# A change to a kernel

A Trainium2 kernel in raw Bass for eight cores. Each change is traced through the code before it is run; then its result is given, and at the end why.

## The inputs

From the reference program:

~~~python
kernel_name = 'mk_recurrent_d1_jaxref_1024_9f5075'
def setup_inputs(seed: int = 0):
    np.random.seed(seed)
    _w = jnp.asarray
    def _L0_attn_setup():
        import jax, jax.numpy as jnp
        import numpy as np
        DECAY_MIN = 0.9
        DECAY_MAX = 0.999
        def _reference_tuple_inner(x, Wq, Wk, Wv, Wo, bo, Wg, bg, decay_param):
            B, L, D = x.shape
            M = Wq.shape[1]
            decay = DECAY_MIN + jax.nn.sigmoid(decay_param) * (DECAY_MAX - DECAY_MIN)
            q = x @ Wq
            k = x @ Wk
            v = x @ Wv
            gates = jax.nn.sigmoid(x @ Wg + bg)[..., 0]
            S0 = jnp.zeros((B, M, M), x.dtype)
            def scan_fn(S, inp):
                q_t, k_t, v_t, g_t = inp
                gk = k_t * g_t[:, None]
                gv = v_t * g_t[:, None]
                S = decay * S + gk[:, :, None] * gv[:, None, :]
                out_t = jnp.einsum('bd,bde->be', q_t, S)
                return (S, out_t)
            S_final, outs = jax.lax.scan(scan_fn, S0, (q.transpose(1, 0, 2), k.transpose(1, 0, 2), v.transpose(1, 0, 2), gates.T))
            outs = outs.transpose(1, 0, 2)
            y = outs @ Wo + bo
            return (y, S_final)
        key = jax.random.key(seed)
        ks = jax.random.split(key, 6)
        B, L, D, M = (8, 4096, 1024, 64)
        s = 0.02
        return {'x': jax.random.normal(ks[0], (B, L, D), jnp.float32), 'Wq': jax.random.normal(ks[1], (D, M), jnp.float32) * s, 'Wk': jax.random.normal(ks[2], (D, M), jnp.float32) * s, 'Wv': jax.random.normal(ks[3], (D, M), jnp.float32) * s, 'Wo': jax.random.normal(ks[4], (M, D), jnp.float32) * s, 'bo': jnp.zeros((D,), jnp.float32), 'Wg': jax.random.normal(ks[5], (D, 1), jnp.float32) * s, 'bg': jnp.zeros((1,), jnp.float32), 'decay_param': jnp.full((1,), 0.5, jnp.float32)}
    _L0_attn_in = _L0_attn_setup()
    def _L0_ffn_setup():
        import jax, jax.numpy as jnp
        import numpy as np
        DIM = 1024
        HIDDEN = 3072
        SCALE = 1.0 / 127.0
        def _dequant(w_int, dtype):
            return w_int.astype(dtype) * jnp.asarray(SCALE, dtype)
        key = jax.random.key(seed)
        k_x, k_g, k_u, k_d = jax.random.split(key, 4)
        x = jax.random.normal(k_x, (4, 2048, DIM), dtype=jnp.float32)
        w_gate = jax.random.randint(k_g, (HIDDEN, DIM), -127, 128, dtype=jnp.int32)
        w_up = jax.random.randint(k_u, (HIDDEN, DIM), -127, 128, dtype=jnp.int32)
        w_down = jax.random.randint(k_d, (DIM, HIDDEN), -127, 128, dtype=jnp.int32)
        return {'x': x, 'w_gate': w_gate, 'w_up': w_up, 'w_down': w_down}
    _L0_ffn_in = _L0_ffn_setup()
    _d = {
        "L0_attn_x": _L0_attn_in["x"],
        "L0_attn_Wq": _L0_attn_in["Wq"],
        "L0_attn_Wk": _L0_attn_in["Wk"],
        "L0_attn_Wv": _L0_attn_in["Wv"],
        "L0_attn_Wo": _L0_attn_in["Wo"],
        "L0_attn_bo": _L0_attn_in["bo"],
        "L0_attn_Wg": _L0_attn_in["Wg"],
        "L0_attn_bg": _L0_attn_in["bg"],
        "L0_attn_decay_param": _L0_attn_in["decay_param"],
        "L0_ffn_w_gate": _L0_ffn_in["w_gate"],
        "L0_ffn_w_up": _L0_ffn_in["w_up"],
        "L0_ffn_w_down": _L0_ffn_in["w_down"],
    }
    _x0 = _d["L0_attn_x"]
    _d["L0_attn_x"] = jax.random.normal(jax.random.fold_in(jax.random.key(seed), 1), (4, 4096, 1024), dtype=_x0.dtype)
    del _x0
    return _d
~~~

## The kernel

This version passes the check below. Parts that the changes do not touch are left out, as marked.

~~~python
import numpy as np
import ml_dtypes
from contextlib import ExitStack
import concourse.bass as bass
import concourse.mybir as mybir
from concourse.bass_utils import run_bass_kernel_spmd
F32 = mybir.dt.float32
F16 = mybir.dt.float16
BF16 = mybir.dt.bfloat16
I32 = mybir.dt.int32
AF = mybir.ActivationFunctionType
OP = mybir.AluOpType
D = 1024
M = 64
H = 3072
N = 2048
NH = N // 2
NCH = N // 128
HCH = NCH // 2
NDC = D // 128
NHC = H // 128
WC = 194
NXS = 4
NGU = 5
NPAIR = NHC // 2
NCST = 64 + 192 + 4 + NCH + 2
QS = float(np.float32(1.0 / 127.0))
EPS = 1e-5
DECAY_MIN, DECAY_MAX = 0.9, 0.999
SIDE = ("tr", "cw", "kvg", "qkT", "px", "S0", "score", "recur")
PLAIN = [(0, 0), (1, 0), (0, 1), (1, 1)]
def stage_order():
    order = [("x_load", i) for i in range(NXS)]
    order += [("decay_0", 0), ("stats", 0), ("stats", 1), ("norm", 0), ("gu_load", 0),
              ("stats", 2), ("norm", 1), ("tr", 0), ("wa_load", 0),
              ("stats", 3), ("norm", 2), ("gu_load", 1), ("tr", 1), ("norm", 3),
              ("tr", 2), ("tr", 3), ("decay_1", 0)]
    order += [("x_load", i) for i in range(4, 8)]
    order += [("plain", 0), ("stats", 4), ("gu_load", 2), ("norm", 4), ("h", 0),
              ("stats", 5), ("gu_load", 3), ("norm", 5), ("stats", 6)]
    order += [("plain", 1), ("tr", 4), ("kvg", 0), ("norm", 6), ("h", 1), ("stats", 7),
              ("tr", 5), ("kvg", 1), ("norm", 7), ("tr", 6), ("kvg", 2),
              ("gu_load", 4), ("tr", 7), ("kvg", 3)]
    order += [("plain", 2), ("TS_0", 1), ("h", 2), ("kvg", 4), ("px_load", 0)]
    order += [("plain", 3), ("h", 3), ("TS_1", 1), ("kvg", 5), ("decay_2", 0)]
    slots = [[] for _ in range(4 * NPAIR)]
    slots[4] = [("kvg", 6), ("px_load", 1), ("cw", 0)]
    slots[5] = [("kvg", 7)]
    slots[7] = [("gates_0", 0)]
    slots[9] = [("gates_1", 0)]
    slots[12] = [("kvs_v", 0)]
    slots[16] = [("kvs_k", 0)]
    for i in range(16):
        slots[5 + 2 * i].append(("px_sq", i))
        slots[7 + 2 * i].append(("px", i))
        if i % 2 == 1 and i // 2 + 2 < 8:
            slots[7 + 2 * i].append(("px_load", i // 2 + 2))
    for c in range(HCH):
        slots[10 + 2 * c].append(("qkT", c))
    slots[38] += [("px_gates_0", 0)]
    slots[40] += [("px_gates_1", 0)]
    slots[41] += [("px_gates_2", 0)]
    slots[43] += [("S0", 0)]
    slots[44] += [("res_load", 0), ("res_load", 1)]
    for k in range(5):
        slots[43 + k] += [("score", k), ("mask", k)]
        if k > 0:
            slots[43 + k].append(("recur", k - 1))
    for pos in range(4, 4 * NPAIR):
        order.append(("win", pos))
        order += [("wd_load", n) for n in range(NHC) if 6 + n * 3 // 2 == pos]
        order += slots[pos]
    order += [("x_load", 8 + i) for i in range(NXS)]
    between = [[("recur", 4)], [("norm", 8), ("stats", 9), ("recur", 5), ("tr", 8)],
               [("norm", 10), ("x_load", 14), ("stats", 11), ("recur", 6), ("tr", 10)],
               [("norm", 12), ("stats", 13), ("recur", 7), ("tr", 12)],
               [("norm", 14), ("stats", 15), ("tr", 14), ("kvg", 9)],
               [("kvg", 11), ("kvg", 12), ("TS_0", 12)], [("kvg", 14), ("TS_1", 12)], [("qkT", 8)]]
    behind = [[("score", 5), ("mask", 5), ("stats", 8)],
              [("norm", 9), ("x_load", 12), ("x_load", 13), ("stats", 10), ("score", 6), ("mask", 6), ("tr", 9)],
              [("norm", 11), ("x_load", 15), ("stats", 12), ("score", 7), ("mask", 7), ("tr", 11)],
              [("norm", 13), ("stats", 14), ("tr", 13), ("kvg", 8)],
              [("norm", 15), ("tr", 15), ("kvg", 10)], [("kvg", 13)], [("kvg", 15)], [("qkT", 9)]]
    for i in range(HCH):
        if i >= 2:
            order.append(("res_load", i))
        order.append(("down_0", i))
        if i > 0:
            order.append(("final_1", i - 1))
        order += between[i] + [("down_1", i), ("final_0", i)] + behind[i]
    order.append(("final_1", HCH - 1))
    slots = [[] for _ in range(4 * NPAIR)]
    for c in range(2, HCH):
        slots[c].append(("qkT", 8 + c))
    slots[2].append(("gates_0", 1))
    slots[4].append(("gates_1", 1))
    slots[6].append(("kvs_v", 1))
    slots[7].append(("kvs_k", 1))
    for k in range(HCH):
        slots[12 + 3 * k] += [("score", 8 + k), ("mask", 8 + k)]
        slots[14 + 3 * k] += [("recur", 8 + k)]
    for pos in range(4 * NPAIR):
        order += [("win", 4 * NPAIR + pos)] + slots[pos]
    for i in range(HCH):
        order += [("res_load", 8 + i), ("down_0", 8 + i)]
        if i > 0:
            order.append(("final_1", 7 + i))
        order += [("down_1", 8 + i), ("final_0", 8 + i)]
    order.append(("final_1", 15))
    return order
def build_nc():
    nc = bass.Bass("TRN2", target_bir_lowering=False)
    xpfm = nc.dram_tensor("xpfm", [8, 128, NDC * 256], F32, kind="ExternalInput").ap()
    xtm = nc.dram_tensor("xtm", [N, D], F32, kind="ExternalInput").ap()
    wall = nc.dram_tensor("wall", [128, NDC * WC], F32, kind="ExternalInput").ap()
    wob = nc.dram_tensor("wob", [M + 1, D], F32, kind="ExternalInput").ap()
    wgu = nc.dram_tensor("wgu", [NHC, 128, 2048], I32, kind="ExternalInput").ap()
    wdt = nc.dram_tensor("wdt", [NHC, 128, 1024], I32, kind="ExternalInput").ap()
    cst = nc.dram_tensor("cst", [128, NCST], F32, kind="ExternalInput").ap()
    out = nc.dram_tensor("out", [N, D], F32, kind="ExternalOutput").ap()
    order = stage_order()
    with ExitStack() as stack:
        E_ = stack.enter_context
        sb = lambda name, shape, dt: E_(nc.sbuf_tensor(name, shape, dt))
        xnT = sb("xnT", [128, NDC * NH], F16)
        wd = sb("wd", [128, NHC * 1024], BF16)
        hT = sb("hT", [128, NHC * NH], BF16)
        gu = [sb(f"gu{i}", [128, 2048], F16) for i in range(NGU)]
        xs = [sb(f"xs{i}", [128, D], F32) for i in range(NXS)]
        xnt = [sb(f"xnt{i}", [128, D], F16) for i in range(2)]
        xpsq = [sb(f"xpsq{i}", [128, NDC * 128], BF16) for i in range(2)]
# ... lines 132 to 174 left out
        bank = [E_(nc.psum_tensor(f"bank{i}", [128, 512], F32)) for i in range(8)]
        W_A, W_B, W_D = bank[4:6], bank[0:2], bank[2:4]
        sem = lambda name: E_(nc.semaphore(name))
        ld_const = sem("ld_const")
        ld_wa = sem("ld_wa")
        ld_wo = sem("ld_wo")
        ld_x = [sem(f"ld_x{i}") for i in range(NXS)]
        ld_xp = [sem(f"ld_xp{i}") for i in range(2)]
        ld_gate = [sem(f"ld_gate{i}") for i in range(NGU)]
        ld_up = [sem(f"ld_up{i}") for i in range(NGU)]
        ld_wd = sem("ld_wd")
        ld_res = [sem(f"ld_res{i}") for i in range(2)]
# ... lines 187 to 200 left out
        pe_m4 = sem("pe_m4")
        pe_m5 = sem("pe_m5")
        pe_m6 = sem("pe_m6")
        pe_m7 = sem("pe_m7")
        pe_down = sem("pe_down")
        pe_wo = sem("pe_wo")
        act_norm = sem("act_norm")
        act_xnT = sem("act_xnT")
        act_qkT = sem("act_qkT")
# ... lines 210 to 234 left out
        dve_T = sem("dve_T")
        dve_S = sem("dve_S")
        dve_add = sem("dve_add")
        dve_h = sem("dve_h")
# ... lines 239 to 246 left out
        def xnT_by_act(i):
            return i % 4 == 0
        def xnT_done(i):
            if xnT_by_act(i):
                return act_xnT, sum(xnT_by_act(j) for j in range(i + 1))
            return dve_xnT, sum(not xnT_by_act(j) for j in range(i + 1))
        def read_out(stage, i):
            if stage == "tr":
                return xnT_done(i)
            sem_of = {"cw": dve_cw, "kvg": dve_kvg, "qkT": act_qkT, "px": dve_px, "S0": dve_S0,
                      "score": dve_mask, "recur": dve_state}
            return sem_of[stage], i + 1
        side_bank, side_free, at = {}, {}, [None, None]
        for n, unit in enumerate(u for u in order if u[0] in SIDE and not (u[0] == "tr" and u[1] < 4)):
            side_bank[unit] = bank[6 + n % 2]
            if at[n % 2]:
                side_free[unit] = read_out(*at[n % 2])
            at[n % 2] = unit
        for i in range(4):
            side_bank["tr", i] = bank[2 + i]
        def gu_loads(idx):
            return 16 * (idx // NGU + 1)
        def hcols(hc, n0, n):
            return slice(hc * NH + n0, hc * NH + n0 + n)
        block = stack.enter_context(nc.Block())
        @block.tensor
        def _(pe):
            def plain(k):
                hc, nh = PLAIN[k]
                buf = gu[hc % NGU]
                gate, up = bank[2 * (k % 3)], bank[2 * (k % 3) + 1]
                if nh == 0:
                    pe.wait_ge(ld_gate[hc % NGU], gu_loads(hc))
                if hc == 0:
                    pe.wait_ge(*xnT_done(nh * 4))
# ... lines 282 to 290 left out
                if nh == 0:
                    pe.wait_ge(ld_up[hc % NGU], gu_loads(hc))
                for dc in range(NDC):
                    mm = pe.matmul(out=up[:], lhsT=buf[:, 1024 + dc * 128:1024 + (dc + 1) * 128],
                                   rhs=xnT[:, dc * NH + nh * 512:dc * NH + nh * 512 + 512],
                                   start=(dc == 0), stop=(dc == NDC - 1))
                mm.then_inc(pe_up, 1)
            def product(out, weight, moving, start):
                for d in range(4):
                    mm = pe.matmul(out=out[:], lhsT=weight(d), rhs=moving(d), start=(start and d == 0),
                                   stop=(d == 3), skip_group_check=True)
                return mm
            def win(k):
                g, q = k // 4, k % 4
                w, half, first = g - 1, g // NPAIR, g in (1, NPAIR)
                buf = [gu[(2 * g + i) % NGU] for i in range(2)]
                A = lambda m, r, c: lambda d: buf[r - 1][:, m * 1024 + (4 * c - 4 + d) * 128:
                                                         m * 1024 + (4 * c - 3 + d) * 128]
                B = lambda r, c: lambda d: xnT[:, (4 * r - 4 + d) * NH + (c - 1) * 512:
                                               (4 * r - 4 + d) * NH + c * 512]
                S = lambda i, m: lambda d: S_w[i - 1][:, m * 512 + d * 128:m * 512 + (d + 1) * 128]
                T = lambda i: lambda d: T_w[i - 1][:, d * 512:(d + 1) * 512]
                if q == 0:
                    if first:
                        pe.wait_ge(ld_gate[2 * g % NGU], gu_loads(2 * g))
                        pe.wait_ge(ld_up[2 * g % NGU], gu_loads(2 * g))
                    if g == NPAIR:
                        pe.wait_ge(dve_sg, 15)
                    else:
                        pe.wait_ge(act_silu, 4 * g)
                    product(W_A[0], A(0, 1, 1), B(1, 1), True).then_inc(pe_m1, 1)
                    if first:
                        pe.wait_ge(dve_S, 4 * w + 1)
                    product(W_D[0], S(1, 0), T(1), True).then_inc(pe_m5, 1)
                    if g == NPAIR:
                        pe.wait_ge(dve_sg, 16)
                    else:
                        pe.wait_ge(dve_h, 4 * g)
                    product(W_A[1], A(1, 1, 1), B(1, 1), True).then_inc(pe_m1, 1)
                    product(W_D[1], S(1, 1), T(1), True).then_inc(pe_m5, 1)
                elif q == 1:
                    if first:
                        pe.wait_ge(dve_S, 4 * w + 2)
                    pe.wait_ge(act_seed, 4 * w + 1)
                    product(W_A[0], S(2, 0), T(2), False).then_inc(pe_m6, 1)
                    product(W_B[0], A(0, 1, 2), B(2, 1), False).then_inc(pe_m2, 1)
                    pe.wait_ge(act_seed, 4 * w + 3)
                    product(W_A[1], S(2, 1), T(2), False).then_inc(pe_m6, 1)
                    product(W_B[1], A(1, 1, 2), B(2, 1), False).then_inc(pe_m2, 1)
                elif q == 2:
                    if first:
                        pe.wait_ge(dve_S, 4 * w + 4)
                    pe.wait_ge(dve_add, 4 * w + 1)
                    product(W_A[0], S(3, 0), T(3), False).then_inc(pe_m7, 1)
                    product(W_D[0], S(4, 0), B(2, 2), False).then_inc(pe_m3, 1)
                    pe.wait_ge(dve_add, 4 * w + 2)
                    product(W_A[1], S(3, 1), T(3), False).then_inc(pe_m7, 1)
                else:
                    if first:
                        pe.wait_ge(dve_T, 4 * half + 4)
                    pe.wait_ge(dve_add, 4 * w + 3)
                    product(W_A[0], A(0, 2, 2), T(4), False).then_inc(pe_m4, 1)
                    product(W_D[1], S(4, 1), B(2, 2), False).then_inc(pe_m3, 1)
                    pe.wait_ge(dve_add, 4 * w + 4)
                    product(W_A[1], A(1, 2, 2), T(4), False).then_inc(pe_m4, 1)
            def down(i, dh):
                for hc in range(NHC):
                    if i % 8 == 0 and dh == 0 and hc == NHC - 2:
                        pe.wait_ge(dve_h, (i // 8 + 1) * 4 * NPAIR)
                    mm = pe.matmul(out=bank[2 * (i % 2) + dh][:],
                                   lhsT=hT[:, hcols(hc, (i % 8) * 128, 128)],
                                   rhs=wd[:, hc * 1024 + dh * 512:hc * 1024 + dh * 512 + 512],
                                   start=(hc == 0), stop=(hc == NHC - 1))
                mm.then_inc(pe_down, 1)
            def down_0(i):
                if i == 0:
                    pe.wait_ge(ld_wd, 16 * NHC)
                if i % 8 >= 2:
                    pe.wait_ge(act_final, 2 * (i - 2) + 2)
                down(i, 0)
            def down_1(i):
                if i == 0:
                    pe.wait_ge(ld_wo, 16)
                if i % 8 >= 1:
                    pe.wait_ge(dve_sg, 2 * i)
                pe.wait_ge(dve_state, i + 1)
                for dh in range(2):
                    mm = pe.matmul(out=bank[4 + dh][:], lhsT=outsa[:, (i % 8) * 128:(i % 8 + 1) * 128],
                                   rhs=wo[:, dh * 512:(dh + 1) * 512], start=True, stop=True)
                mm.then_inc(pe_wo, 1)
                down(i, 1)
            pe.wait_ge(ld_const, 16)
            for stage, i in order:
                ps = side_bank.get((stage, i))
                if (stage, i) in side_free:
                    pe.wait_ge(*side_free[stage, i])
                if stage == "tr":
                    pe.wait_ge(act_norm, i + 1)
                    for dc in range(NDC):
                        mm = pe.transpose(out=ps.bitcast(F16)[:, dc * 128:(dc + 1) * 128],
                                          in_=xnt[i % 2][:, dc * 128:(dc + 1) * 128],
                                          identity=id16)
                    mm.then_inc(pe_tr, 1)
                elif stage == "cw":
                    pe.wait_ge(ld_wa, 16)
                    for dc in range(NDC):
                        mm = pe.matmul(out=ps[:, 0:129], lhsT=mean_w,
                                       rhs=wa[:, dc * WC:dc * WC + 129],
                                       start=(dc == 0), stop=(dc == NDC - 1))
                    mm.then_inc(pe_cw, 1)
                elif stage == "kvg":
                    pe.wait_ge(*xnT_done(i))
                    for dc in range(NDC):
                        c0 = dc * NH + (i % 8) * 128
                        mm = pe.matmul(out=ps[:, 0:WC], lhsT=xnT[:, c0:c0 + 128],
                                       rhs=wa[:, dc * WC:(dc + 1) * WC],
                                       start=(dc == 0), stop=(dc == NDC - 1))
                    mm.then_inc(pe_kvg, 1)
                elif stage == "qkT":
                    c = i % 8
                    pe.wait_ge(dve_kvg, i + 1)
                    pe.transpose(out=ps.bitcast(BF16)[0:M, 0:128], in_=qtk[:, c * 64:(c + 1) * 64],
                                 identity=idb)
                    pe.transpose(out=ps.bitcast(BF16)[0:M, 128:256],
                                 in_=kv[:, c * 128:c * 128 + 64],
                                 identity=idb).then_inc(pe_qkT, 1)
                elif stage == "px":
                    t, c0 = i // 2, i % 2 * 1024
                    if i % 2 == 0:
                        pe.wait_ge(ld_xp[t % 2], 16 * (t // 2 + 1))
                    for dc in range(NDC):
                        pe.matmul(out=ps[:, 0:130], lhsT=xp[t % 2][:, c0 + dc * 128:c0 + (dc + 1) * 128],
# ... lines 423 to 443 left out
                elif stage == "recur":
# ... lines 445 to 448 left out
                    if i == 0:
                        pe.wait_ge(dve_S0, 1)
                    else:
                        pe.wait_ge(dve_state, i)
                    v_c = kvs[:, c * 128 + 64:(c + 1) * 128]
# ... lines 454 to 456 left out
                    pe.matmul(out=ps[0:M, 128:192], lhsT=kvs[:, c * 128:c * 128 + 64], rhs=v_c,
                              start=True, stop=True).then_inc(pe_recur, 1)
                elif stage == "plain":
                    plain(i)
                elif stage == "win":
                    win(i)
                elif stage == "down_0":
                    down_0(i)
                elif stage == "down_1":
                    down_1(i)
        @block.vector
        def _(v):
            def B_blk(r, c):
                return bass.AP(xnT, (4 * r - 4) * NH + (c - 1) * 512, [[NDC * NH, 128], [NH, 4], [1, 512]])
            def A_blk(g, r, c):
                return bass.AP(gu[(2 * g + r - 1) % NGU], (4 * c - 4) * 128,
                               [[2048, 128], [1024, 2], [1, 512]])
            def wait_weights(g, r):
                idx = 2 * g + r - 1
                v.wait_ge(ld_gate[idx % NGU], gu_loads(idx))
                v.wait_ge(ld_up[idx % NGU], gu_loads(idx))
            def S1(g):
                wait_weights(g, 2)
                v.tensor_tensor(out=S_w[0][:], in0=A_blk(g, 2, 1), in1=A_blk(g, 2, 2),
                                op=OP.add).then_inc(dve_S, 1)
            def S2(g):
                wait_weights(g, 1)
                v.wait_ge(dve_S, 4 * (g - 1) + 1)
                v.tensor_tensor(out=S_w[1][:], in0=S_w[0][:], in1=A_blk(g, 1, 1),
                                op=OP.subtract).then_inc(dve_S, 1)
            def S3(g):
                v.tensor_tensor(out=S_w[2][:], in0=A_blk(g, 1, 1), in1=A_blk(g, 2, 1),
                                op=OP.subtract).then_inc(dve_S, 1)
            def S4(g):
                v.wait_ge(dve_S, 4 * (g - 1) + 2)
                v.tensor_tensor(out=S_w[3][:], in0=A_blk(g, 1, 2), in1=S_w[1][:],
                                op=OP.subtract).then_inc(dve_S, 1)
            def h_of(g, r, c, up, silu):
                v.scalar_tensor_tensor(out=hT[:, hcols((2 * g + r - 1) % NHC, (c - 1) * 512, 512)],
                                       in0=up, scalar=QS, in1=silu, op0=OP.mult,
                                       op1=OP.mult).then_inc(dve_h, 1)
            v.memset(econst[:], float(np.exp(-1.0)))
            v.memset(outsa[M:M + 1, :], 1.0)
            v.memset(mhalf[:], -0.5).then_inc(dve_const, 1)
            for stage, i in order:
                ps = side_bank.get((stage, i))
                if stage == "stats":
                    v.wait_ge(ld_x[i % NXS], 16 * (i // NXS + 1))
                    v.bn_stats(out=bst[i % 2][:, 0:6], in_=xs[i % NXS][:, 0:512])
                    v.bn_stats(out=bst[i % 2][:, 6:12],
                               in_=xs[i % NXS][:, 512:1024]).then_inc(dve_bst, 1)
                    v.wait_ge(dve_bst, i + 1)
                    v.bn_aggr(out=mv[:, 2 * i:2 * i + 2], in_=bst[i % 2][:]).then_inc(dve_mv, 1)
                    v.wait_ge(dve_mv, i + 1)
                    v.tensor_scalar(out=ve[:, i:i + 1], in0=mv[:, 2 * i + 1:2 * i + 2], scalar1=EPS,
                                    scalar2=None, op0=OP.add).then_inc(dve_ve, 1)
                elif stage == "norm":
                    v.wait_ge(pool_rs, i + 1)
                    v.scalar_tensor_tensor(out=nb[:, i:i + 1], in0=mv[:, 2 * i:2 * i + 1], scalar=-1.0,
                                           in1=rs[:, i:i + 1], op0=OP.mult,
                                           op1=OP.mult).then_inc(dve_nb, 1)
                elif stage == "tr" and not xnT_by_act(i):
                    v.wait_ge(pe_tr, i + 1)
                    v.tensor_copy(out=bass.AP(xnT, (i % 8) * 128, [[NDC * NH, 128], [NH, NDC], [1, 128]]),
                                  in_=ps.bitcast(F16)[:]).then_inc(dve_xnT, 1)
                elif stage == "decay_1":
                    v.wait_ge(pool_dec, 1)
                    v.tensor_scalar(out=dtmp[1][:], in0=dtmp[0][:], scalar1=1.0, scalar2=None,
# ... lines 525 to 531 left out
                elif stage == "cw":
                    v.wait_ge(pe_cw, 1)
                    v.tensor_copy(out=cwn[:], in_=ps[:, 0:129]).then_inc(dve_cw, 1)
                elif stage == "kvg":
                    c = i % 8
                    if i == 0:
# ... lines 538 to 561 left out
                elif stage in ("kvs_v", "kvs_k"):
                    half_of = lambda t, c0: bass.AP(t, c0, [[HCH * 128, 128], [128, HCH], [1, 64]])
                    per_token = lambda t: bass.AP(t, 8 * i, [[NCH, 128], [1, HCH], [0, 64]])
                    if stage == "kvs_v":
                        v.wait_ge(dve_gate, 3 * i + 3)
                        v.tensor_tensor(out=half_of(kvs, 64), in0=half_of(kv, 64), in1=per_token(g8),
                                        op=OP.mult)
                    else:
                        v.tensor_tensor(out=half_of(kvs, 0), in0=half_of(kv, 0), in1=per_token(gw8),
                                        op=OP.mult).then_inc(dve_kvs, 1)
# ... lines 572 to 598 left out
                elif stage == "px_gates_1":
# ... lines 600 to 603 left out
                    v.tensor_scalar(out=t16[0][:], in0=t16[3][:], scalar1=bgb, scalar2=None,
                                    op0=OP.add).then_inc(dve_pzn, 1)
                elif stage == "px_gates_2":
                    v.wait_ge(pool_pe, 1)
                    v.wait_ge(pool_pw, 2)
# ... lines 609 to 651 left out
                elif stage == "TS_0":
# ... lines 653 to 657 left out
                    v.tensor_tensor(out=T_w[0], in0=B_blk(1, 2), in1=B_blk(1, 1),
                                    op=OP.subtract).then_inc(dve_T, 1)
                    S1(i)
                    v.wait_ge(dve_T, 4 * half + 1)
                    v.tensor_tensor(out=T_w[1], in0=B_blk(2, 2), in1=T_w[0],
                                    op=OP.subtract).then_inc(dve_T, 1)
                    S2(i)
                elif stage == "TS_1":
                    half = i // NPAIR
                    v.tensor_tensor(out=T_w[2], in0=B_blk(2, 2), in1=B_blk(1, 2),
                                    op=OP.subtract).then_inc(dve_T, 1)
                    S3(i)
                    S4(i)
                    v.wait_ge(dve_T, 4 * half + 2)
                    v.tensor_tensor(out=T_w[3], in0=B_blk(2, 1), in1=T_w[1],
                                    op=OP.subtract).then_inc(dve_T, 1)
                elif stage == "win":
                    g, q = i // 4, i % 4
                    w = g - 1
                    following = g % NPAIR != NPAIR - 1
                    if q == 1:
                        if following:
                            v.wait_ge(pe_m5, 2 * w + 2)
                            S1(g + 1)
                        for m in range(2):
                            v.wait_ge(act_seed, 4 * w + 2 * m + 2)
                            v.wait_ge(pe_m6, 2 * w + m + 1)
                            v.tensor_tensor(out=W_D[m][:], in0=W_A[m][:], in1=m5[m][:],
                                            op=OP.add).then_inc(dve_add, 1)
                        if following:
                            S2(g + 1)
                        v.wait_ge(act_silu, 4 * g + 1)
                        v.wait_ge(pe_m2, 2 * w + 2)
                        h_of(g, 1, 1, W_B[1][:], sg[0])
                    elif q == 2:
                        for m in range(2):
                            v.wait_ge(pe_m7, 2 * w + m + 1)
                            v.tensor_tensor(out=m5[m][:], in0=W_A[m][:], in1=m5[m][:],
                                            op=OP.add).then_inc(dve_add, 1)
                        if following:
                            S3(g + 1)
                    elif q == 3:
                        v.wait_ge(act_silu, 4 * g + 2)
                        v.wait_ge(dve_add, 4 * w + 4)
                        h_of(g, 2, 2, m5[1][:], sg[1])
                        v.wait_ge(act_silu, 4 * g + 3)
                        v.wait_ge(pe_m3, 2 * w + 2)
                        h_of(g, 1, 2, W_D[1][:], sg[2])
                        v.wait_ge(act_silu, 4 * g + 4)
                        v.wait_ge(pe_m4, 2 * w + 2)
                        h_of(g, 2, 1, W_A[1][:], sg[0])
                        if following:
                            S4(g + 1)
                elif stage in ("final_0", "final_1"):
                    dh = int(stage == "final_1")
                    cols = slice(dh * 512, (dh + 1) * 512)
                    v.wait_ge(act_final, 2 * i + dh + 1)
                    if dh == 0:
                        v.wait_ge(pe_wo, i + 1)
                        v.wait_ge(ld_res[i % 2], 16 * (i // 2 + 1))
                    v.tensor_tensor(out=gf[:, cols], in0=gf[:, cols], in1=bank[4 + dh][:],
                                    op=OP.mult).then_inc(dve_sg, 1)
                    v.wait_ge(dve_sg, 2 * i + dh + 1)
                    v.tensor_tensor(out=xr[i % 2][:, cols], in0=gf[:, cols],
                                    in1=xr[i % 2][:, cols], op=OP.add).then_inc(dve_res, 1)
        @block.scalar
        def _(s):
            s.dma_start(out=con[:], in_=cst).then_inc(ld_const, 16)
            s.wait_ge(dve_const, 1)
            s.activation(out=tscr[:], in_=mhalf[:], func=AF.Silu)
            for stage, i in order:
                ps = side_bank.get((stage, i))
                if stage == "norm":
                    s.wait_ge(dve_nb, i + 1)
                    if i >= 2:
                        s.wait_ge(pe_tr, i - 1)
                    s.activation(out=xnt[i % 2][:], in_=xs[i % NXS][:], func=AF.Identity,
                                 scale=rs[:, i:i + 1], bias=nb[:, i:i + 1]).then_inc(act_norm, 1)
                elif stage == "tr" and xnT_by_act(i):
                    s.wait_ge(pe_tr, i + 1)
                    s.activation(out=bass.AP(xnT, (i % 8) * 128, [[NDC * NH, 128], [NH, NDC], [1, 128]]),
# ... lines 739 to 744 left out
                elif stage == "px_sq":
# ... lines 746 to 750 left out
                    s.activation(out=xpsq[i % 2][:], in_=xp[t % 2][:, i % 2 * 1024:i % 2 * 1024 + 1024],
                                 func=AF.Square).then_inc(act_pxsq, 1)
                elif stage == "plain":
                    s.wait_ge(pe_gate, i + 1)
                    if i >= 2:
# ... lines 756 to 758 left out
                elif stage == "win":
                    g, q = i // 4, i % 4
                    w = g - 1
                    if q == 0:
                        for m in range(2):
                            s.wait_ge(pe_m1, 2 * w + m + 1)
                            s.activation(out=W_B[m][:], in_=W_A[m][:],
                                         func=AF.Copy).then_inc(act_seed, 1)
                            s.wait_ge(pe_m5, 2 * w + m + 1)
                            s.activation(out=m5[m][:], in_=W_D[m][:],
                                         func=AF.Copy).then_inc(act_seed, 1)
# ... lines 770 to 773 left out
                    elif q == 2:
# ... lines 775 to 778 left out
                        s.activation(out=sg[2], in_=W_D[0][:], func=AF.Silu,
                                     scale=QS).then_inc(act_silu, 1)
                    else:
                        s.wait_ge(pe_m4, 2 * w + 1)
                        s.activation(out=sg[0], in_=W_A[0][:], func=AF.Silu,
                                     scale=QS).then_inc(act_silu, 1)
                elif stage in ("final_0", "final_1"):
                    dh = int(stage == "final_1")
                    s.wait_ge(pe_down, 2 * i + dh + 1)
                    if i >= 1:
                        s.wait_ge(dve_res, 2 * i + dh - 1)
                    s.activation(out=gf[:, dh * 512:(dh + 1) * 512],
                                 in_=bank[2 * (i % 2) + dh][:], func=AF.Silu,
                                 scale=QS).then_inc(act_final, 1)
        @block.gpsimd
        def _(g):
            def load_gu(idx):
                buf, hc = gu[idx % NGU], idx % NHC
                g.dma_start(out=buf[:, 0:1024],
                            in_=wgu[hc][:, 0:1024]).then_inc(ld_gate[idx % NGU], 16)
                g.dma_start(out=buf[:, 1024:2048],
                            in_=wgu[hc][:, 1024:2048]).then_inc(ld_up[idx % NGU], 16)
            for stage, i in order:
                if stage == "gu_load":
                    load_gu(i)
                elif stage == "wa_load":
                    g.dma_start(out=wa[:], in_=wall).then_inc(ld_wa, 16)
                elif stage == "decay_0":
                    g.wait_ge(ld_const, 16)
                    g.wait_ge(dve_const, 1)
                    g.tensor_tensor(out=dtmp[0][:], in0=econst[:], in1=decb,
                                    op=OP.pow).then_inc(pool_dec, 1)
                elif stage == "decay_1":
                    g.wait_ge(dve_dcy, 3)
                    g.tensor_tensor(out=pw[:, 0:4], in0=bass.AP(dcy, 0, [[1, 128], [0, 4]]),
                                    in1=pexp[:, 0:4], op=OP.pow).then_inc(pool_pw, 1)
                elif stage == "decay_2":
                    g.tensor_tensor(out=pw[:, 4:4 + NCH], in0=bass.AP(dcy, 0, [[1, 128], [0, NCH]]),
                                    in1=pexp[:, 4:4 + NCH], op=OP.pow).then_inc(pool_pw, 1)
                elif stage == "stats":
                    g.wait_ge(dve_ve, i + 1)
                    g.tensor_tensor(out=rs[:, i:i + 1], in0=ve[:, i:i + 1], in1=mhalf[:],
                                    op=OP.pow).then_inc(pool_rs, 1)
                elif stage == "gates_0":
                    g.wait_ge(dve_zn, i + 1)
# ... lines 824 to 839 left out
                elif stage == "wd_load":
                    if i == 0:
                        g.dma_start(out=wo[:], in_=wob).then_inc(ld_wo, 16)
                    g.dma_start(out=wd[:, i * 1024:(i + 1) * 1024], in_=wdt[i]).then_inc(ld_wd, 16)
                elif stage == "plain" and i >= 2:
                    g.wait_ge(pe_up, i + 1)
                    load_gu(i + 3)
                elif stage == "win":
                    pair, w = i // 4, i // 4 - 1
                    if i % 4 == 1 and 2 * pair + 5 < 2 * NHC:
                        g.wait_ge(pe_m2, 2 * w + 2)
                        g.wait_ge(dve_S, 4 * w + 4)
                        load_gu(2 * pair + 5)
                    elif i % 4 == 3 and 2 * pair + 6 < 2 * NHC:
                        g.wait_ge(pe_m4, 2 * w + 2)
                        load_gu(2 * pair + 6)
        @block.sync
        def _(y):
            for stage, i in order:
                if stage == "x_load":
                    if 8 <= i < 12:
                        y.wait_ge((pe_m5, pe_m6, pe_m7, pe_m4)[i - 8], 2 * (NPAIR - 1))
                    elif i >= NXS:
                        y.wait_ge(act_norm, 4 if i < 8 else i - NXS + 1)
                    y.dma_start(out=xs[i % NXS][:],
                                in_=xtm[i * 128:(i + 1) * 128, :]).then_inc(ld_x[i % NXS], 16)
                elif stage == "res_load":
                    if i == 0:
                        y.wait_ge(pe_px, NCH)
                        y.wait_ge(act_pxsq, NCH)
                    if i >= 2:
                        y.wait_ge(st_out[i % 2], 32 * (i // 2))
                    y.dma_start(out=xr[i % 2][:],
                                in_=xtm[i * 128:(i + 1) * 128, :]).then_inc(ld_res[i % 2], 16)
                elif stage in ("final_0", "final_1"):
                    dh = int(stage == "final_1")
                    cols = slice(dh * 512, (dh + 1) * 512)
                    y.wait_ge(dve_res, 2 * i + dh + 1)
                    y.dma_start(out=out[i * 128:(i + 1) * 128, cols],
                                in_=xr[i % 2][:, cols]).then_inc(st_out[i % 2], 16)
            y.wait_ge(st_out[0], 32 * 8)
            y.wait_ge(st_out[1], 32 * 8)
    return nc
_CACHE = {}
def _get_nc():
    if "nc" not in _CACHE:
        nc = build_nc()
        nc.finalize()
        _CACHE["nc"] = nc
    return _CACHE["nc"]
def make_in_maps(L0_attn_x, L0_attn_Wq, L0_attn_Wk, L0_attn_Wv, L0_attn_Wo,
# ... lines 891 to 933 left out
    for core in range(8):
        b, hf = core // 2, core % 2
        xs = np.ascontiguousarray(x[b, hf * N:(hf + 1) * N, :])
        if hf == 1:
            xp = np.ascontiguousarray(
                x[b, 0:N, :].T.reshape(NDC, 128, 8, 2, 128).transpose(2, 1, 3, 0, 4)
                .reshape(8, 128, NDC * 256))
        else:
            xp = np.zeros((8, 128, NDC * 256), f32)
        in_maps.append({
# ... lines 944 to 957 left out
    for core in range(8):
# ... lines 959 to 962 left out
~~~

## The check

Each version is built for the chip and then run in the instruction-level simulator with its race detector on. The run must end, and the outputs must be finite and agree with the reference within bounds. A version can fail by a data race, a semaphore race, a deadlock, NaN or inf, wrong values, a read of memory that it has not written, or a refusal by the build. The simulator fills memory that was never written with NaN and refuses most reads of bytes that still belong to an earlier tile. The race detector takes semaphore waits and drains, with what follows from them, as order. Queue order serves between TensorE's matmuls and transposes, except in the row-tile case below; on another engine it does not order a compute instruction's write after an earlier compute instruction's read, whatever the distance. It also counts as data races, when nothing orders them, two engines on one PSUM bank and 32-partition quadrant, reads included; two matmuls from different row tiles of one tiling mode into one bank and quadrant; and two Pool instructions in which different Q7 cores both read or both write the same 16 partitions, the cores being counted from each operand's start partition. A wait on an engine's compute instruction covers its earlier compute instructions. Most reads of SBUF or PSUM bytes last written under another tensor's name are refused, padding included.

## Change 1, to the kernel above

~~~diff
--- before.py
+++ after.py
@@ -31,16 +31,15 @@
 PLAIN = [(0, 0), (1, 0), (0, 1), (1, 1)]
 def stage_order():
     order = [("x_load", i) for i in range(NXS)]
-    order += [("decay_0", 0), ("stats", 0), ("stats", 1), ("norm", 0), ("gu_load", 0),
-              ("stats", 2), ("norm", 1), ("tr", 0), ("wa_load", 0),
-              ("stats", 3), ("norm", 2), ("gu_load", 1), ("tr", 1), ("norm", 3),
-              ("tr", 2), ("tr", 3), ("decay_1", 0)]
-    order += [("x_load", i) for i in range(4, 8)]
-    order += [("plain", 0), ("stats", 4), ("gu_load", 2), ("norm", 4), ("h", 0),
+    order += [("decay_0", 0), ("gu_load", 0), ("stats", 0), ("wa_load", 0), ("stats", 1), ("norm", 0),
+              ("x_load", 4), ("gu_load", 1), ("stats", 2), ("norm", 1), ("x_load", 5), ("tr", 0),
+              ("stats", 3), ("norm", 2), ("x_load", 6), ("tr", 1), ("norm", 3), ("x_load", 7),
+              ("decay_1", 0), ("tr", 2), ("tr", 3), ("gu_load", 2)]
+    order += [("kvg", 0), ("plain", 0), ("stats", 4), ("norm", 4), ("h", 0),
               ("stats", 5), ("gu_load", 3), ("norm", 5), ("stats", 6)]
-    order += [("plain", 1), ("tr", 4), ("kvg", 0), ("norm", 6), ("h", 1), ("stats", 7),
-              ("tr", 5), ("kvg", 1), ("norm", 7), ("tr", 6), ("kvg", 2),
-              ("gu_load", 4), ("tr", 7), ("kvg", 3)]
+    order += [("plain", 1), ("tr", 4), ("kvg", 1), ("norm", 6), ("h", 1), ("stats", 7),
+              ("tr", 5), ("kvg", 2), ("norm", 7), ("tr", 6), ("kvg", 3),
+              ("gu_load", 4), ("tr", 7)]
     order += [("plain", 2), ("TS_0", 1), ("h", 2), ("kvg", 4), ("px_load", 0)]
     order += [("plain", 3), ("h", 3), ("TS_1", 1), ("kvg", 5), ("decay_2", 0)]
     slots = [[] for _ in range(4 * NPAIR)]
@@ -59,7 +58,7 @@
         slots[10 + 2 * c].append(("qkT", c))
     slots[38] += [("px_gates_0", 0)]
     slots[40] += [("px_gates_1", 0)]
-    slots[41] += [("px_gates_2", 0)]
+    slots[42] += [("px_gates_2", 0)]
     slots[43] += [("S0", 0)]
     slots[44] += [("res_load", 0), ("res_load", 1)]
     for k in range(5):
@@ -319,8 +318,7 @@
                     else:
                         pe.wait_ge(act_silu, 4 * g)
                     product(W_A[0], A(0, 1, 1), B(1, 1), True).then_inc(pe_m1, 1)
-                    if first:
-                        pe.wait_ge(dve_S, 4 * w + 1)
+                    pe.wait_ge(dve_S, 4 * w + 1)
                     product(W_D[0], S(1, 0), T(1), True).then_inc(pe_m5, 1)
                     if g == NPAIR:
                         pe.wait_ge(dve_sg, 16)
@@ -329,8 +327,7 @@
                     product(W_A[1], A(1, 1, 1), B(1, 1), True).then_inc(pe_m1, 1)
                     product(W_D[1], S(1, 1), T(1), True).then_inc(pe_m5, 1)
                 elif q == 1:
-                    if first:
-                        pe.wait_ge(dve_S, 4 * w + 2)
+                    pe.wait_ge(dve_S, 4 * w + 2)
                     pe.wait_ge(act_seed, 4 * w + 1)
                     product(W_A[0], S(2, 0), T(2), False).then_inc(pe_m6, 1)
                     product(W_B[0], A(0, 1, 2), B(2, 1), False).then_inc(pe_m2, 1)
@@ -392,13 +389,14 @@
                                           identity=id16)
                     mm.then_inc(pe_tr, 1)
                 elif stage == "cw":
-                    pe.wait_ge(ld_wa, 16)
                     for dc in range(NDC):
                         mm = pe.matmul(out=ps[:, 0:129], lhsT=mean_w,
                                        rhs=wa[:, dc * WC:dc * WC + 129],
                                        start=(dc == 0), stop=(dc == NDC - 1))
                     mm.then_inc(pe_cw, 1)
                 elif stage == "kvg":
+                    if i == 0:
+                        pe.wait_ge(ld_wa, 16)
                     pe.wait_ge(*xnT_done(i))
                     for dc in range(NDC):
                         c0 = dc * NH + (i % 8) * 128
@@ -676,16 +674,11 @@
                     w = g - 1
                     following = g % NPAIR != NPAIR - 1
                     if q == 1:
-                        if following:
-                            v.wait_ge(pe_m5, 2 * w + 2)
-                            S1(g + 1)
                         for m in range(2):
                             v.wait_ge(act_seed, 4 * w + 2 * m + 2)
                             v.wait_ge(pe_m6, 2 * w + m + 1)
                             v.tensor_tensor(out=W_D[m][:], in0=W_A[m][:], in1=m5[m][:],
                                             op=OP.add).then_inc(dve_add, 1)
-                        if following:
-                            S2(g + 1)
                         v.wait_ge(act_silu, 4 * g + 1)
                         v.wait_ge(pe_m2, 2 * w + 2)
                         h_of(g, 1, 1, W_B[1][:], sg[0])
@@ -694,12 +687,13 @@
                             v.wait_ge(pe_m7, 2 * w + m + 1)
                             v.tensor_tensor(out=m5[m][:], in0=W_A[m][:], in1=m5[m][:],
                                             op=OP.add).then_inc(dve_add, 1)
-                        if following:
-                            S3(g + 1)
                     elif q == 3:
                         v.wait_ge(act_silu, 4 * g + 2)
                         v.wait_ge(dve_add, 4 * w + 4)
                         h_of(g, 2, 2, m5[1][:], sg[1])
+                        if following:
+                            v.wait_ge(pe_m5, 2 * w + 2)
+                            S1(g + 1)
                         v.wait_ge(act_silu, 4 * g + 3)
                         v.wait_ge(pe_m3, 2 * w + 2)
                         h_of(g, 1, 2, W_D[1][:], sg[2])
@@ -707,6 +701,8 @@
                         v.wait_ge(pe_m4, 2 * w + 2)
                         h_of(g, 2, 1, W_A[1][:], sg[0])
                         if following:
+                            S2(g + 1)
+                            S3(g + 1)
                             S4(g + 1)
                 elif stage in ("final_0", "final_1"):
                     dh = int(stage == "final_1")
@@ -800,6 +796,8 @@
                             in_=wgu[hc][:, 1024:2048]).then_inc(ld_up[idx % NGU], 16)
             for stage, i in order:
                 if stage == "gu_load":
+                    if i == 0:
+                        g.wait_ge(ld_x[0], 16)
                     load_gu(i)
                 elif stage == "wa_load":
                     g.dma_start(out=wa[:], in_=wall).then_inc(ld_wa, 16)
@@ -860,7 +858,7 @@
                     if 8 <= i < 12:
                         y.wait_ge((pe_m5, pe_m6, pe_m7, pe_m4)[i - 8], 2 * (NPAIR - 1))
                     elif i >= NXS:
-                        y.wait_ge(act_norm, 4 if i < 8 else i - NXS + 1)
+                        y.wait_ge(act_norm, i - NXS + 1)
                     y.dma_start(out=xs[i % NXS][:],
                                 in_=xtm[i * 128:(i + 1) * 128, :]).then_inc(ld_x[i % NXS], 16)
                 elif stage == "res_load":
~~~

### Trace

1. Hunks, in order.
 - stage_order, start: `gu_load 0` and `wa_load` move earlier, `x_load 4..7` interleave with the norms, and `kvg 0` moves before `plain 0`. `kvg 1..3` shift, which changes the bank 6/7 alternation.
 - `px_gates_2` moves from slot 41 to 42.
 - PE win q0 and q1: the `dve_S` waits (4w+1, 4w+2) become unconditional.
 - PE: the `ld_wa` wait moves from `cw` to `kvg` 0.
 - DVE win: S1(g+1) moves from q1 to the middle of q3. S2 (from q1) and S3 (from q2) move to the end of q3, before S4. Touches S_w[0..3], the gu buffers, dve_S.
 - Pool: `gu_load` 0 waits `ld_x[0]` ≥ 16.
 - Sync: x_load 4..7 wait `act_norm` i-3 instead of 4.

2. x_load 4..7. Load 4 writes xs[0] after `act_norm` ≥ 1. Norm 0 on ACT waited for `dve_nb` 1, which follows `pool_rs` 1, `dve_ve` 1 and `dve_bst` 1, so bn_stats 0 has finished as well. Load 7 waits for 4 with the same chain. Both readers of xs are ordered by `y.wait_ge(act_norm, i - NXS + 1)`.

3. Can the new Pool wait on `ld_x[0]` ≥ 16 be met by load 4's increment as well? Pool order is decay_0, gu_load 0, stats 0. Load 4 needs act_norm 1, which needs pool_rs 1, which Pool issues after its wait. The increment is ordered after the wait. Load 0 itself waits for nothing, so there is no cycle.

4. `kvg 0` early. PE waits `ld_wa` ≥ 16 at i == 0 and xnT_done(0). Pool issues wa_load after gu_load 0 and its `dve_ve` wait, with no dependence on PE's kvg. `cw` sits later on PE at slot 4, so its load is already awaited. The DVE part for i == 0 is partly left out and is not judged.

5. Side banks. The units now begin kvg0→6, tr4→7, kvg1→6, tr5→7, kvg2→6, tr6→7, kvg3→6, tr7→7, kvg4→6, kvg5→7. `side_free` is recomputed from the same order, so kvg1 waits dve_kvg 1 and tr5 waits act_xnT for tr4 (4%4==0, done by ACT, count 2). The first users, kvg0 and tr4, have untouched banks. plain 0..3 use banks 0..5, and tr 0..3 use 2..5 as before. Closed for the printed lines.

6. `px_gates_2` to slot 42: its DVE body is partly left out; S0 is still behind it in slot 43. Nothing printed speaks against it.

7. Overwriting S_w in the new places. S1(g+1) writes S_w[0], read by m5 of group g; `v.wait_ge(pe_m5, 2 * w + 2)` covers it. S2, S3 and S4 follow `v.wait_ge(pe_m4, 2 * w + 2)`, and the last m4 is behind every m6, m7 and m3 on PE. DVE's own earlier reads (S2(g) of S_w[0], S4(g) of S_w[1]) are covered: DVE waited for pe_m7, whose matmul waited for dve_add 4w+1, a DVE instruction issued after S4(g).

8. Reading S_w on PE. m5 waits dve_S 4w+1, m6 waits 4w+2. In q2 a window that is not `first` has no dve_S wait for S3 and S4, but `pe.wait_ge(dve_add, 4 * w + 1)` waits for a DVE add of win(g) q1. That add follows S4(g) in the DVE stream, and a wait on an engine's compute instruction covers its earlier compute instructions. Closed.

9. Deadlock around the new waits? PE m5 of group g needs S1(g), issued in DVE win(g-1) q3 after act_silu, dve_add and pe_m5 of group g-1, and needing idx 2g+1. That load is issued by Pool at win(g-2) q1 (2(g-2)+5), which waits dve_S 4(g-3)+4, i.e. S4(g-2). S2(g) needs idx 2g, issued at win(g-3) q3. All dependencies point backwards.

10. Removed position, accompanying waits: S2 also carries `wait_weights(g, 1)`, the wait on ld_gate and ld_up for idx 2g. Who else waits for idx 2g before PE reads it? PE waits on `ld_gate[2 * g % NGU]` only `if first`, g = 1 and 12. In every other group the first product is `product(W_A[0], A(0, 1, 1), B(1, 1), True)`, reading gu[2g%5][:, 0:512], behind only `pe.wait_ge(act_silu, 4 * g)`.
 Before the change S2(g) stood in DVE win(g-1) q1, ahead of the q2 adds. PE in win(g-1) q3 waits dve_add 4(g-2)+3, which covered S2(g) and therefore the landing of idx 2g.
 After the change S2(g) is the DVE's work after the last h_of of win(g-1) q3, behind all four adds. The dve_add waits no longer cover it.

11. Does act_silu 4g replace it? That activation is ACT's q3 of group g-1: it waits `pe_m4` 2(g-2)+1 and reads W_A[0]. Its PE chain reaches dve_add 4(g-2)+3, whose earlier DVE work ends at S4(g-1), i.e. weights 2g-2 and 2g-1. No wait on idx 2g there. The new `pe.wait_ge(dve_S, 4 * w + 1)` stands after the first product, and S1(g) waits only for idx 2g+1. `dve_h` 4g before the second m1 is also ahead of S2(g), so the up half A(1,1,1) is exposed as well. The first wait that covers idx 2g is dve_S 4w+2 in q1, after both m1 products.

12. Could other work cover it by chance? Take g = 10, win position 40: idx 20, buffer 0. Pool issues it at position 31 (pair 7 q3). The last px_load is at 7+2·11 = 29, before it, so even a wait on a px load says nothing about idx 20. The px stages end at 37, and their side_free waits name DVE or ACT readouts no later than that, while S2(10) is at position 39. wd loads are not awaited until down_0. Hence PE at win 40 reads gu[0][:, 0:512] while nothing orders the DMA write of idx 20 before it. The Trainium skill's DMA page says only the completion semaphore orders a dependent access, so Pool's issue of the DMA orders nothing. Earlier groups are exposed too; g = 2 reads idx 4 in gu[4], unless a px load's wait on the same queue were counted, which that page does not allow. Non-first groups of the second half lose the same cover.

13. Sem reuse of ld_gate: idx 2g+5 is loaded after pe_m2 and dve_S 4w+4 of group g, behind DVE's wait for idx 2g. No semaphore race.

14. Weighing: the S_w reads and writes, the x loads and the Pool wait close. The removed cover over the even weight tiles does not. It is a missing order rather than a late value: on the simulated timing the load is issued long before, so values may well be right, but the race detector goes by waits. Forecast: a data race between the DMA write of a gu tile and the first m1 matmul of a window group that is not `first`.

Verdict before the run: it fails with a data race (chance of passing: 7 in 100).

### Result

The version failed with a data race.

~~~text
RaceCondition: Single-core race (core 0)
READ(gu0) without proper synchronization with prior op WRITE(gu0) that updates ld_gate0 to 80, but this READ only waited on ld_gate0 >= 64. The prior op is SDMA packets on SWDGE queue 0 (qPoolDynamic) engines 0,1,2,3,4,5,6,7,8,9,10,11,12,13,14,15 (#67 on engine 0).
Prior Instruction I-5485 :  PL DMACopy out=[dt.float16@gu0_set:[[2048, 128], [1, 1024]]] in=[dt.int32@wgu_set+5242880:[[2048, 128], [1, 1024]]] queue=qPoolDynamic mode=Copy oob_is_err=True cce_op=AluOpType.bypass single_packet=False ant_dge_precooked=False  update:S[ld_gate0]+=16
Current Instruction I-1212 :  PE Matmult out=[dt.float32@bank4_set:[[512, 128], [1, 512]]] in=[dt.float16@xnT_set:[[8192, 128], [1, 512]], dt.float16@gu0_set:[[2048, 128], [1, 128]]] start_tensor_calc=True stop_tensor_calc=False tile_size=(128, 128) tile_position=(0, 0) 
~~~

## Trying a fix

Steps 10 to 12 found it: I-1212 (bank4, gu0) reads tile 20 of group 10; I-5485 loads it, taking ld_gate0 to 80, while only 64 is covered. PE needs both ld_gate and ld_up waits before m1, in every group, keeping S2's new place.

~~~diff
--- before.py
+++ after.py
@@ -311,7 +311,6 @@
                 T = lambda i: lambda d: T_w[i - 1][:, d * 512:(d + 1) * 512]
                 if q == 0:
-                    if first:
-                        pe.wait_ge(ld_gate[2 * g % NGU], gu_loads(2 * g))
-                        pe.wait_ge(ld_up[2 * g % NGU], gu_loads(2 * g))
+                    pe.wait_ge(ld_gate[2 * g % NGU], gu_loads(2 * g))
+                    pe.wait_ge(ld_up[2 * g % NGU], gu_loads(2 * g))
                     if g == NPAIR:
                         pe.wait_ge(dve_sg, 15)
~~~

Both halves of the even tile are now awaited ahead of the first m1. The odd tile stays covered by S1 through dve_S 4w+1. The next increment, from tile 2g+5, follows pe_m2 of the same group, hence these waits, so no semaphore race arises. Tile 2g is issued by group g-3 at the latest, so no cycle forms. What remains is a second fault in left-out lines around kvg 0 or px_gates_2, which seems less likely than a pass. Chance of passing: 87 in 100.

The patched version passed the check.

The run confirms that the `ld_gate` and `ld_up` waits cure the fault and that the rest of change 1 passes with them; the patched version was not run on a chip. "in every group" holds at most for the first m1. The second already stands behind `dve_S, 4 * w + 1`, so the `ld_up` wait adds order that the fault did not call for. Moving that `dve_S` wait ahead of the first m1 would also have covered the even tile: S1 waits in full for the odd tile, which Pool issues after it on all 16 engines.

## Why change 1 failed

The deciding rule is in the Trainium skill's DMA page: data has landed only when the full increment has arrived, so here the reader needs a chain of waits back to it, or to the full increment of a DMA that Pool issues later on all 16 engines.

Before the change that chain began at `wait_weights(g, 1)` in `S2(g)`, ahead of the q 2 adds that PE awaited in win(g-1). The full wait for idx 2g+1 in `S1(g)`, then in q 1, covered idx 2g as well, and the change moved it behind those adds too. For the first m1 product of group 10 nothing replaced either wait.

A chip has no other order here, so it could read stale weights; not run.

The trace in hindsight. The forecast was right, and by the real cause: steps 10 to 12 decided it.

Step 12 is false in "which that page does not allow". The page says an increment lands only after every earlier write from that SDMA engine, across its queues, and SWDGE posts on all 16. A full px load semaphore therefore covers earlier gu loads, if Pool issues the px load too.

By the same rule step 11 goes too far. `S1(g)` waits in full for idx 2g+1, which Pool issues after idx 2g. The waits on `dve_S, 4 * w + 1` and on `dve_h, 4 * g`, whose instruction follows `S1(g)`, therefore cover idx 2g, so the second m1 product is not exposed and `dve_S, 4 * w + 2` is not the first cover. Only the first m1 product stands ahead of them.

That likely explains why g = 10 comes first: idx 18 is issued at position 27, ahead of the px load at 29, and px 14 at 35 waits for that load before win 36. The px load's queue is left out. Steps 4 and 6 rested partly on left-out lines; the patched version keeps those edits and passed.

To carry over. When a block that contains a load wait is moved later on one engine, list every other engine that reads the loaded tile and relied on that wait through a chain of semaphores, and recount the chain for a group without its own load wait.
